# A change to a kernel

A Trainium2 kernel in raw Bass. Each change is traced through the code before it is run; then its result is given, and at the end why.

## The inputs

From the reference program:

~~~python
kernel_name = 'mk_perceiver_d2_seqx_r4_f1c90a'
~~~

The reference program's inputs, by name, type and shape:

~~~text
x: float32 [8, 64, 512]
ctx_1024: float32 [8, 1601, 256]
mask_BxS2_bf1: bool [8, 1601]
L0_xattn_Wq: float32 [512, 512]
L0_xattn_bq: float32 [512]
L0_xattn_Wk: float32 [256, 512]
L0_xattn_bk: float32 [512]
L0_xattn_Wv: float32 [256, 512]
L0_xattn_bv: float32 [512]
L0_xattn_Wkv_dca: float32 [256, 1024]
L0_xattn_bkv_dca: float32 [1024]
L0_xattn_qn_w: float32 [32]
L0_xattn_qn_b: float32 [32]
L0_xattn_kn_w: float32 [32]
L0_xattn_kn_b: float32 [32]
L0_xattn_kn_dca_w: float32 [32]
L0_xattn_kn_dca_b: float32 [32]
L0_xattn_Wo: float32 [512, 512]
L0_xattn_bo: float32 [512]
L0_attn_W_Q: float32 [16, 128, 512]
L0_attn_W_K: float32 [16, 128, 512]
L0_attn_W_V: float32 [16, 128, 512]
L0_attn_W_O: float32 [16, 512, 128]
L0_ffn_gate_w: float32 [8, 512]
L0_ffn_w_up: float32 [1408, 512]
L0_ffn_w_gate: float32 [1408, 512]
L0_ffn_w_down: float32 [512, 1408]
L0_ffn_up_A: float32 [8, 16, 512]
L0_ffn_up_B: float32 [8, 1408, 16]
L0_ffn_gate_A: float32 [8, 16, 512]
L0_ffn_gate_B: float32 [8, 1408, 16]
L0_ffn_down_A: float32 [8, 16, 1408]
L0_ffn_down_B: float32 [8, 512, 16]
L1_xattn_Wq: float32 [512, 2048]
L1_xattn_Wk: float32 [256, 1024]
L1_xattn_Wv: float32 [256, 1024]
L1_xattn_Wo: float32 [2048, 512]
L1_attn_w_qkv: float32 [2560, 512]
L1_attn_w_o: float32 [512, 2048]
L1_ffn_w_up: float32 [1024, 512]
L1_ffn_w_down: float32 [512, 1024]
~~~

## The kernel

This version passes the check below. Parts that the changes do not touch are left out, as marked.

~~~python
from contextlib import ExitStack
import numpy as np
import concourse.bass as bass
import concourse.mybir as mybir
F32 = mybir.dt.float32
F32R = mybir.dt.float32r
BF16 = mybir.dt.bfloat16
U8 = mybir.dt.uint8
U32 = mybir.dt.uint32
ALU = mybir.AluOpType
ACT = mybir.ActivationFunctionType
AX = mybir.AxisListType
P = 128
B, S, D = 8, 64, 512
# ... lines 15 to 51 left out
class Schedule:
    def __init__(self, steps):
        self.steps, self.part, self.place, self.counts = steps, None, {}, {}
    def begin(self, part):
        self.part = part
# ... lines 57 to 60 left out
    def find(self, part, step, name):
        bank, n = self.place[part, name]
        if part != "prologue":
            n = n + self.counts.get(("prologue", bank), 0) + self.counts.get(("body", bank), 0) * step
# ... lines 65 to 510 left out
def x0_main_attention(nc, c, d, ps, qT, wkv, bk, kn, ctxT, y, load_context, y_loaded, load_output):
    with Stage(nc, "x0b") as st:
# ... lines 513 to 582 left out
        apart = st.sem("apart")
# ... lines 584 to 595 left out
        with nc.Block() as block:
# ... lines 597 to 603 left out
            def _(pe):
                def make(seq, e):
# ... lines 606 to 609 left out
                    if kind == "Y":
# ... lines 611 to 614 left out
                        pe.sem_inc(apart, 1)
# ... lines 616 to 627 left out
                    if kind == "W":
# ... lines 629 to 645 left out
                    if kind == "V":
# ... lines 647 to 675 left out
                def step(part, seq, n):
# ... lines 677 to 734 left out
                    if t is not None:
# ... lines 736 to 742 left out
                        if kt == FULL:
                            pe.sem_inc(apart, 1)
# ... lines 745 to 752 left out
            def _(g_):
                def deviations(seq, half, j):
# ... lines 755 to 757 left out
                    g_.sem_inc(apart, 1)
# ... lines 759 to 764 left out
                def step(part, seq, n):
                    t = lagged(part, n, LAG_SUB)
                    if t is not None and t % KT and not (part == "last" and t >= LATE):
# ... lines 768 to 776 left out
                        g_.sem_inc(apart, 1)
# ... lines 778 to 903 left out
            def _(act):
                def take(seq, e):
# ... lines 906 to 923 left out
                    if e[0] == "W":
# ... lines 925 to 932 left out
                    if e[0] == "V":
# ... lines 934 to 1004 left out
def self_attention_0(nc, c, d):
    with Stage(nc, "a0") as st:
# ... lines 1007 to 1033 left out
        def window(h, text):
            return [(h + {"W": 1, "N": -1, "F": -1, "V": -1, "O": -2}.get(w[0], 0), w[0], int(w[1:] or 0))
                    for w in text.split()]
        FULL_WINDOW = "W0 P0 N W1 P1 O W2 P2 G F S V"
        STEPS = HA // 2 - 2
        def plan(part):
            if part == "prologue":
                return ([(0, "W", k) for k in range(3)] + window(0, "W0 P0 W1 P1 W2 P2 G S")
                        + window(1, "W0 P0 N W1 P1 W2 P2 G F S V"))
            if part == "body":
                return window(0, FULL_WINDOW) + window(1, FULL_WINDOW)
            return window(0, FULL_WINDOW) + window(1, "P0 N P1 O P2 G F S V") + window(2, "N O F V") + window(3, "O")
        sched = Schedule(STEPS)
        for part in ("prologue", "body", "last"):
# ... lines 1048 to 1064 left out
        def steps(eng, body):
            body("prologue", 0, 0)
# ... lines 1067 to 1069 left out
        with nc.Block() as block:
# ... lines 1071 to 1093 left out
            def _(pe):
# ... lines 1095 to 1103 left out
                def body(part, i, first):
                    for off, op, k in plan(part):
                        u, h = off % 2, first + off
                        nth = (i if part != "prologue" else -1) + (1 + off // 2)
                        if op in "WGPSFV":
                            out, done = wait_free(pe, part, i, (off, op, k))
                        if op == "W" and k == 0:
                            pe.wait_ge(wn_loaded[u], 48 * nth + 48)
                        if op == "G":
                            pe.wait_ge(won_loaded[u], 16 * nth + 16)
                        if op in "WG":
                            for j in range(DC):
                                src = wn[u][k][:, j * P:(j + 1) * P] if op == "W" else won[u][:, j, :]
# ... lines 1117 to 1144 left out
                        if op == "V":
# ... lines 1146 to 1151 left out
                        if op == "O":
# ... lines 1153 to 1162 left out
            def _(act):
# ... lines 1164 to 1168 left out
                def body(part, i, first):
                    for off, op, k in plan(part):
# ... lines 1171 to 1177 left out
                        if op == "W" and k == 2:
                            act.activation(wvT[u][:, :], src, ACT.Copy).then_inc(done, 1)
                        elif op == "W":
                            act.activation(wT[u][k][0][:, :], src, ACT.Copy).then_inc(wT_hi, 1)
                        if op == "G":
# ... lines 1183 to 1191 left out
                        if op == "V":
# ... lines 1193 to 1195 left out
            def _(v):
# ... lines 1197 to 1205 left out
                def body(part, i, first):
                    for off, op, k in plan(part):
                        u, h = off % 2, first + off
                        if op in "WGV":
                            if op == "W" and k == 2:
# ... lines 1211 to 1214 left out
                            hi_done, lo_done, n, (hi, lo) = {
                                "W": (wT_hi, wT_done, 2 * h + (k + 1), wT[u][k % 2]), "G": (wo_hi, wo_done, h + 1, woT[u]),
                                "V": (z_hi, z_done, h + 1, zT[u])}[op]
# ... lines 1218 to 1224 left out
                        if op == "N":
# ... lines 1226 to 1378 left out
def ffn_hidden(nc, c, d, ps, cb, mk, a0, ad, bdT):
    with Stage(nc, "fh") as st:
# ... lines 1381 to 1409 left out
        apart = st.sem("apart")
# ... lines 1411 to 1413 left out
        U, G, LOW = ps[:, 2, :], ps[:, 3, :], (ps[:, 4, :], ps[:, 5, :])
        def window(off, text):
            return [(off + {"W": 1, "w": 1, "L": 1, "l": 1, "A": -1}.get(w[0], 0), w[0], int(w[1:] or 0))
                    for w in text.split()]
        TILE = "U0 G0 W0 W1 w0 w1 U1 G1 A0 A1 L l D d"
        STEPS = (HT - 3) // 2
        assert HT == 2 * STEPS + 3
        def plan(part):
            if part == "prologue":
                return window(0, "W0 w0 W1 w1 L l") + window(1, "U0 G0 W0 W1 w0 w1 U1 G1 L l D d")
            if part == "body":
                return window(0, TILE) + window(1, TILE)
            return window(0, TILE) + window(1, "U0 G0 U1 G1 D d A0 A1") + window(2, "A0 A1")
        sched = Schedule(STEPS)
        for part in ("prologue", "body", "last"):
# ... lines 1429 to 1445 left out
        def steps(eng, body):
            body("prologue", 0, -1)
# ... lines 1448 to 1450 left out
        def nth_of_parity(part, i, off):
            return (i if part != "prologue" else -1) + (off + 1) // 2
        with nc.Block() as block:
            @block.sync
            def _(sp):
# ... lines 1456 to 1466 left out
                def reload(u, m):
                    sp.wait_ge(w_done, 3 * m - 3)
                    sp.sem_inc(apart, 1)
                    load(u, m)
                    sp.wait_ge(wd_done, m - 1)
                    sp.sem_inc(apart, 1)
# ... lines 1473 to 1481 left out
            def _(pe):
# ... lines 1483 to 1486 left out
                def body(part, i, first):
                    for off, op, k in plan(part):
                        u, h = (off + 1) % 2, first + off
                        nth = nth_of_parity(part, i, off)
                        if op in "WLD":
                            out, done = wait_free(pe, part, i, (off, op, k))
                            if op == "W" and k == 0:
# ... lines 1494 to 1496 left out
                            pe.sem_inc(apart, 1)
                            srcs = {"W": [wn[u][k][:, j * P:(j + 1) * P] for j in range(DC)],
# ... lines 1499 to 1503 left out
                        if op in "UG":
                            m = "UG".index(op)
                            bank, ready, read = ((U, u_ready, silu_done), (G, g_ready, prod_done))[m]
# ... lines 1507 to 1561 left out
            def _(g_):
                def body(part, i, first):
                    for off, op, k in plan(part):
                        u, h = (off + 1) % 2, first + off
                        if op == "G" and k == 1:
                            hi, lo = (a[:, bass.ds(h, 1), :].rearrange("p a n -> p (a n)") for a in mixed)
                            g_.wait_ge(both_done, h + 1)
                            g_.sem_inc(apart, 1)
                            g_.tensor_copy(hi, both[u][:, :]).then_inc(mixed_hi, 1)
                            g_.wait_ge(mixed_hi, h + 1)
                            g_.sem_inc(apart, 1)
# ... lines 1573 to 1575 left out
            def _(v):
# ... lines 1577 to 1585 left out
                def body(part, i, first):
                    for off, op, k in plan(part):
# ... lines 1588 to 1602 left out
                        if op == "G":
                            v.wait_ge(silu_done, 2 * h + k + 3)
                            v.wait_ge(g_ready, 2 * h + k + 1)
                            v.tensor_tensor(prod[k], silu[k], G, ALU.mult).then_inc(prod_done, 1)
                            v.wait_ge(prod_done, 2 * h + k + 3)
                            v.tensor_tensor(ch[u][k], prod[k], cb[k][:, :], ALU.mult).then_inc(ch_done, 1)
                            if k == 1:
                                v.wait_ge(ch_done, 2 * h + 2)
                                if part != "prologue":
                                    v.wait_ge(mixed_done, h)
                                    v.sem_inc(apart, 1)
# ... lines 1614 to 1659 left out
        part = lambda i: slice(i * H1 * HD1 // 4, (i + 1) * H1 * HD1 // 4)
# ... lines 1661 to 1732 left out
def x1_attention(nc, c, d, ps, qz, wkT, y, mask8, load_context, y_loaded, mask_loaded):
    with Stage(nc, "x1b") as st:
# ... lines 1735 to 1743 left out
        py = st.sb("py", [P, CC, COLS])
# ... lines 1745 to 1755 left out
        HERE = {1: ("Y", 2, 0), 3: ("Y", 2, 1), 5: ("Y", 3, 0), 6: ("Y", 3, 1), 7: ("Q", 1, 0), 8: ("Q", 1, 1)}
        AHEAD = {14: ("Q", 0, 0), 16: ("Q", 0, 1), 19: ("Y", 0, 0), 20: ("Y", 0, 1), 21: ("Y", 1, 0), 22: ("Y", 1, 1)}
# ... lines 1758 to 1765 left out
        def piece_parts(kind, i, ch):
            if kind == "Q":
# ... lines 1768 to 1770 left out
        def piece_width(kind, i):
            return COLS if kind == "Q" or QUADS1[i][1] > 1 else TAIL1
# ... lines 1773 to 1785 left out
        apart = st.sem("apart")
# ... lines 1787 to 1795 left out
        with nc.Block() as block:
# ... lines 1797 to 1905 left out
            def _(g_):
                def step(part, seq, par, n):
                    t = lagged(part, n, LAG_SUB)
                    if t is not None and t % KT:
# ... lines 1910 to 1918 left out
                        g_.sem_inc(apart, 1)
# ... lines 1920 to 2068 left out
def x1_output(nc, c, d, ps, zT):
    with Stage(nc, "x1c") as st:
        G = 2
        split_pair = lambda name, shape: [st.sb(f"{name}{i}", shape, F32R) for i in ("hi", "lo")]
        wo = [st.sb(f"wo{i}", [P, G, D]) for i in range(H1 // G)]
        w2 = [split_pair(f"w{u}", [P, G, D]) for u in range(2)]
        z2 = [split_pair(f"z{u}", [P, G, B * S]) for u in range(2)]
        loaded, projected = [st.sem(f"loaded{i}") for i in range(H1 // G)], st.sem("projected")
        w_hi, z_hi, w_done, z_done = st.sem("w_hi"), st.sem("z_hi"), st.sem("w_done"), st.sem("z_done")
        used = st.sem("used")
        with nc.Block() as block:
            @block.sync
            def _(sp):
                for i in range(H1 // G):
                    sp.dma_start(wo[i][:, :, :], d["L1_xattn_Wo"][i * G * P:(i + 1) * G * P, :]
                                 .rearrange("(h p) n -> p h n", p=P)).then_inc(loaded[i], 16)
            @block.tensor
            def _(pe):
                for i in range(H1 // G):
                    pe.wait_ge(w_done, i + 1)
                    pe.wait_ge(z_done, i + 1)
                    for t in range(T):
                        for j in range(G):
                            h = G * i + j
                            mm = matmul3(pe, ps[:, t, :], [a[:, j, t * P:(t + 1) * P] for a in z2[i % 2]],
                                         [a[:, j, :] for a in w2[i % 2]], start=(h == 0), stop=(h == H1 - 1))
                        if i == H1 // G - 1:
                            mm.then_inc(projected, 1)
                    if i < H1 // G - 1:
                        mm.then_inc(used, 1)
            @block.scalar
            def _(act):
                for i in range(H1 // G):
                    if i >= 2:
                        act.wait_ge(used, i - 1)
                    act.activation(z2[i % 2][0][:, :, :], zT[:, G * i:G * i + G, :], ACT.Copy).then_inc(z_hi, 1)
                    act.wait_ge(loaded[i], 16)
                    act.activation(w2[i % 2][0][:, :, :], wo[i][:, :, :], ACT.Copy).then_inc(w_hi, 1)
            @block.vector
            def _(v):
                for i in range(H1 // G):
                    v.wait_ge(z_hi, i + 1)
                    split(v, z2[i % 2][0][:, :, :], z2[i % 2][1][:, :, :], zT[:, G * i:G * i + G, :]).then_inc(z_done, 1)
                    v.wait_ge(w_hi, i + 1)
                    split(v, w2[i % 2][0][:, :, :], w2[i % 2][1][:, :, :], wo[i][:, :, :]).then_inc(w_done, 1)
                for t in range(T):
                    v.wait_ge(projected, t + 1)
                    v.tensor_tensor(c.X[:, t, :], c.X[:, t, :], ps[:, t, :], ALU.add)
HR, KVR, HDR = 32, 4, 64
PAIRSR = HR // KVR // 2
def self_attention_1(nc, c, d, load_after, gpsimd_after, scalar_after):
    with Stage(nc, "a1") as st:
        ps = st.psum()
        split_pair = lambda name, shape: [st.sb(f"{name}{i}", shape, F32R) for i in ("hi", "lo")]
        wn = [st.sb(f"wn{u}", [P, D]) for u in range(2)]
        won = [st.sb(f"won{u}", [P, DC, P]) for u in range(2)]
        wkvn = [st.sb(f"wkvn{k}", [HDR, D]) for k in range(2)]
        wT = [split_pair(f"wT{u}", [P, DC * P]) for u in range(2)]
        woT = [split_pair(f"woT{u}", [P, D]) for u in range(2)]
        wkT = split_pair("wkT", [P, DC, 2, HDR])
        wvT = st.sb("wvT", [P, DC, HDR])
        xT = split_pair("xT", [P, DC, B * S])
        zT = [split_pair(f"zT{u}", [P, B * S]) for u in range(2)]
        zeros = st.sb("zeros", [P, P], F32R)
        plain = [st.sb(f"plain{i}", [P, B * S]) for i in range(3)]
        straight = st.sb("straight", [P, B * S])
        crossed = st.sb("crossed", [P, B * S])
        cosine, sine = st.sb("cosine", [P, B * S]), st.sb("sine", [P, B * S])
        turn = st.sb("turn", [P, P])
        qT = [st.sb(f"qT{i}", [P, B * S]) for i in range(2)]
        kT = st.sb("kT", [P, B * S])
        vn = st.sb("vn", [P, T * HDR])
        pT = [st.sb(f"pT{u}", [P, T * P]) for u in range(2)]
        causal = st.sb("causal", [P, P])
        ln = NormTranspose(st, c, ps)
        sm = SmallSoftmax(st, HDR ** -0.5, causal[:, :].unsqueeze(1).broadcast_to([P, T, P]))
        wn_loaded = [st.sem(f"wn_loaded{u}") for u in range(2)]
        won_loaded = [st.sem(f"won_loaded{u}") for u in range(2)]
        kv_loaded, tables_loaded, zeroed = st.sem("kv_loaded"), st.sem("tables_loaded"), st.sem("zeroed")
        x_hi, x_done = st.sem("x_hi"), st.sem("x_done")
        wT_hi, wT_done = st.sem("wT_hi"), st.sem("wT_done")
        wo_hi, wo_done = st.sem("wo_hi"), st.sem("wo_done")
        kv_hi, kv_done = st.sem("kv_hi"), st.sem("kv_done")
        z_hi, z_done = st.sem("z_hi"), st.sem("z_done")
        v_done = st.sem("v_done")
        plain_done = st.sem("plain_done")
        straight_done = st.sem("straight_done")
        rotated = st.sem("rotated")
        apart = st.sem("apart")
        projected = st.sem("projected")
        full = [st.sem(f"full{i}") for i in range(4)]
        free = [st.sem(f"free{i}") for i in range(4)]
# ... lines 2161 to 2177 stand in the diff
        fills = lambda off, op, k: [] if op in "NO" else [(off, op, 0), (off, op, 1)] if op == "S" else [(off, op, k)]
        sched = Schedule(STEPS)
        for part in ("prologue", "body", "last"):
            sched.begin(part)
            fill = 0
            for entry in plan(part):
                for name in fills(*entry):
                    sched.add(name, fill % 4)
                    fill += 1
                if part == "body" and entry[1:] in (("B", 0), ("C", 0), ("A", 1)):
                    fill += 1
        def wait_free(pe, part, i, name):
            bank, n = sched.find(part, i, name)
            pe.wait_ge(free[bank], n + 1)
            return ps[:, bank, :], full[bank]
        def wait_full(eng, part, i, name):
            bank, n = sched.find(part, i, name)
            eng.wait_ge(full[bank], n + 1)
            return ps[:, bank, :], free[bank]
        def wait_copied(eng, part, i, name):
            bank, n = sched.find(part, i, name)
            eng.wait_ge(free[bank], n + 2)
        def head_no(part, i, off):
            return (i if part != "prologue" else -1) + (off + 2) // PAIRSR
        def rotation_no(part, i, off, k):
            return (1 + PAIRSR) * head_no(part, i, off) + (0 if k else 1 + (off + 2) % PAIRSR)
        def steps(eng, body):
            body("prologue", 0, -2)
            with eng.Fori(0, STEPS) as i:
                body("body", i, PAIRSR * i + 2)
            body("last", STEPS, PAIRS - 2)
        with nc.Block() as block:
            @block.sync
            def _(sp):
                w = d["L1_attn_w_qkv"]
                def load_query(u, m):
                    sp.dma_start(wn[u][:, :], w[bass.ds(m * P, P), :]).then_inc(wn_loaded[u], 16)
                def load_out(u, m):
                    sp.dma_start(won[u][:, :, :], d["L1_attn_w_o"][:, bass.ds(m * P, P)]
                                 .rearrange("(t p) n -> p t n", p=P)).then_inc(won_loaded[u], 16)
                def load_kv(g):
                    for k in range(2):
                        sp.dma_start(wkvn[k][:, :], w[bass.ds(g * HDR + (HR + KVR * k) * HDR, HDR), :]
                                     ).then_inc(kv_loaded, 16)
                def reload(u, m):
                    sp.wait_ge(wT_done, m - 1)
                    sp.sem_inc(apart, 1)
                    load_query(u, m)
                    sp.wait_ge(wo_done, m - 1)
                    sp.sem_inc(apart, 1)
                    load_out(u, m)
                load_kv(0)
                load_query(0, 0)
                for dst, src in ((turn, c.tables["turn"]), (cosine, c.tables["cosine"]), (sine, c.tables["sine"]),
                                 (causal, c.tables["causal"])):
                    sp.dma_start(dst[:, :], src).then_inc(tables_loaded, 16)
                load_query(1, 1)
                load_out(0, 0)
                load_out(1, 1)
                with sp.Fori(0, KVR - 1) as g:
                    sp.wait_ge(kv_done, 2 * g + 2)
                    sp.sem_inc(apart, 1)
                    load_kv(g + 1)
                    for j in range(PAIRSR):
                        reload(j % 2, PAIRSR * g + (j + 2))
                for j in range(2):
                    reload(j, PAIRS - 2 + j)
                load_after(sp)
            @block.gpsimd
            def _(g_):
                ln.gpsimd(g_)
                g_.wait_ge(tables_loaded, 64)
                def body(part, i, first):
                    for off, op, k in plan(part):
                        if op != "R":
                            continue
                        n = rotation_no(part, i, off, k)
                        src = plain[2 if k else off % 2]
                        g_.wait_ge(plain_done, n + 1)
                        g_.wait_ge(rotated, n + 1)
                        g_.sem_inc(apart, 1)
# ... lines 2259 to 2262 left out
            def _(pe):
# ... lines 2264 to 2273 left out
                def body(part, i, first):
                    for off, op, k in plan(part):
                        u, m, g = off % 2, first + off, head_no(part, i, off)
                        nth = (PAIRSR // 2 * i if part != "prologue" else -2) + (1 + off // 2)
# ... lines 2278 to 2280 left out
                        if op == "W":
                            pe.wait_ge(wn_loaded[u], 16 * nth + 16)
                            pe.sem_inc(apart, 1)
# ... lines 2284 to 2286 left out
                        if op == "G":
                            pe.wait_ge(won_loaded[u], 16 * nth + 16)
                            pe.sem_inc(apart, 1)
# ... lines 2290 to 2292 left out
                        if op == "A":
                            if k == 0:
                                pe.wait_ge(kv_loaded, 32 * g + 32)
                            pe.sem_inc(apart, 1)
# ... lines 2297 to 2306 left out
                                w = [a[:, :].rearrange("p (j e) -> p j e", j=DC) for a in wT[u]]
                            for j in range(DC):
                                mm = matmul3(pe, out, [a[:, j, :] for a in w], [a[:, j, :] for a in xT],
                                             start=(j == 0), stop=(j == DC - 1))
                            mm.then_inc(done, 1)
                        if op == "C":
                            pe.wait_ge(kv_done, 2 * g + 2)
                            pe.sem_inc(apart, 1)
                            for t in range(T):
                                for j in range(DC):
                                    mm = pe.matmul(out[:, t * HDR:(t + 1) * HDR], c.xT[:, j, t * P:(t + 1) * P],
                                                   wvT[:, j, :], start=(j == 0), stop=(j == DC - 1))
                            mm.then_inc(done, 1)
                        if op == "R":
                            pe.wait_ge(plain_done, rotation_no(part, i, off, k) + 1)
                            pe.matmul(out, turn[:, :], plain[2 if k else u][:, :], start=True, stop=True).then_inc(done, 1)
                        if op == "S":
                            pe.wait_ge(rotated, rotation_no(part, i, off, 0) + 2)
                            for _out, early in outs:
                                pe.sem_inc(early, 1)
                            for t in range(T):
                                for half in range(2):
                                    rows = slice(HDR * half, HDR * half + HDR)
                                    mm = pe.matmul(outs[half][0][:, t * P:(t + 1) * P], qT[u][rows, t * P:(t + 1) * P],
                                                   kT[rows, t * P:(t + 1) * P], start=True, stop=True)
                                    if t == T - 1:
                                        mm.then_inc(sm.scores_ready, 1)
                        if op == "F":
                            pe.wait_ge(sm.probs_ready, 2 * m + k + 1)
                            pe.sem_inc(apart, 1)
                            for t in range(T):
                                mm = pe.transpose(out[:, t * P:(t + 1) * P], sm.probs[k][:, t, :], c.ident[:, :])
                            mm.then_inc(done, 1)
                        if op == "V":
                            for half in range(2):
                                wait_copied(pe, part, i, (off, "F", half))
                            pe.wait_ge(v_done, g + 1)
                            pe.sem_inc(apart, 1)
                            for t in range(T):
                                for half in range(2):
                                    mm = pe.matmul(out[HDR * half:HDR * half + HDR, t * P:(t + 1) * P],
                                                   vn[:, t * HDR:(t + 1) * HDR], pT[half][:, t * P:(t + 1) * P],
                                                   start=True, stop=True)
                            mm.then_inc(done, 1)
                        if op == "O":
                            pe.wait_ge(z_done, m + 1)
                            pe.wait_ge(wo_done, m + 1)
                            final = part == "last" and off == 1
                            for t in range(T):
                                mm = matmul3(pe, ps[:, 4 + t, :], [a[:, t * P:(t + 1) * P] for a in zT[u]],
                                             [a[:, :] for a in woT[u]], start=False, stop=final, skip_group_check=True)
                                if final:
                                    mm.then_inc(projected, 1)
                steps(pe, body)
            @block.scalar
            def _(act):
                ln.scalar(act)
                for t in range(T):
                    act.wait_ge(ln.xT_done, t + 1)
                    act.activation(xT[0][:, :, t * P:(t + 1) * P], c.xT[:, :, t * P:(t + 1) * P], ACT.Copy
                                   ).then_inc(x_hi, 1)
                def body(part, i, first):
                    for off, op, k in plan(part):
                        u, m, g = off % 2, first + off, head_no(part, i, off)
                        if op in "NOR":
                            continue
                        if op == "S":
                            for half in range(2):
                                sm.scalar_exp(act, half, 2 * m + half)
                            continue
                        src, done = wait_full(act, part, i, (off, op, k))
                        if op == "W":
                            act.activation(wT[u][0][:, :], src, ACT.Copy).then_inc(wT_hi, 1)
                        if op == "G":
                            act.activation(woT[u][0][:, :], src, ACT.Copy).then_inc(wo_hi, 1)
                        if op == "A":
                            both = src[:, 0:DC * HDR].rearrange("p (j n) -> p j n", n=HDR)
                            if k == 0:
                                for half in range(2):
                                    act.activation(wkT[0][:, :, half, :], both, ACT.Copy).then_inc(kv_hi, 1)
# ... lines 2387 to 2392 stand in the diff
                        if op == "C":
                            act.activation(vn[:, :], src[:, 0:T * HDR], ACT.Copy).then_inc(done, 1)
                            wait_copied(act, part, i, (off, op, k))
                            act.sem_inc(v_done, 1)
                        if op == "F":
                            act.sem_inc(sm.probs_flipped, 1)
                            act.activation(pT[k][:, :], src, ACT.Copy).then_inc(done, 1)
                        if op == "V":
                            act.activation(zT[u][0][:, :], src, ACT.Copy).then_inc(z_hi, 1)
                steps(act, body)
                scalar_after(act)
            @block.vector
            def _(v):
                for sem in (*free, rotated):
                    v.sem_inc(sem, 1)
                v.memset(zeros[:, :].bitcast(F32), 0.0).then_inc(zeroed, 1)
                ln.vector(v)
                for t in range(T):
                    v.wait_ge(x_hi, t + 1)
                    rows = slice(t * P, (t + 1) * P)
                    split(v, xT[0][:, :, rows], xT[1][:, :, rows], c.xT[:, :, rows]).then_inc(x_done, 1)
                v.wait_ge(tables_loaded, 64)
                def body(part, i, first):
                    for off, op, k in plan(part):
                        u, m, g = off % 2, first + off, head_no(part, i, off)
                        if op in "WGV":
                            src, done = wait_full(v, part, i, (off, op, k))
                            hi_done, lo_done, (hi, lo) = {"W": (wT_hi, wT_done, wT[u]), "G": (wo_hi, wo_done, woT[u]),
                                                          "V": (z_hi, z_done, zT[u])}[op]
                            v.wait_ge(hi_done, m + 1)
                            split(v, hi[:, :], lo[:, :], src).then_inc(done, 1)
                            wait_copied(v, part, i, (off, op, k))
                            v.sem_inc(lo_done, 1)
                        if op == "A":
                            if k == 0:
                                src, done = wait_full(v, part, i, (off, op, k))
                                v.wait_ge(kv_hi, 2 * g + 2)
                                both = src[:, 0:DC * HDR].rearrange("p (j n) -> p j n", n=HDR)
                                split(v, wkT[0][:, :, 0, :], wkT[1][:, :, 0, :], both)
                                split(v, wkT[0][:, :, 1, :], wkT[1][:, :, 1, :], both).then_inc(done, 1)
                            wait_copied(v, part, i, (off, op, k))
                            v.sem_inc(kv_done, 1)
                        if op == "R":
                            n = rotation_no(part, i, off, k)
                            src, done = wait_full(v, part, i, (off, op, k))
                            v.wait_ge(rotated, n + 1)
                            v.tensor_tensor(crossed[:, :], src, sine[:, :], ALU.mult).then_inc(done, 1)
                            wait_copied(v, part, i, (off, op, k))
                            v.wait_ge(straight_done, n + 1)
                            v.tensor_tensor((kT if k else qT[u])[:, :], straight[:, :], crossed[:, :], ALU.add
                                            ).then_inc(rotated, 1)
                        if op == "S":
                            for half in range(2):
                                src, done = wait_full(v, part, i, (off, op, half))
                                sm.vector_before_exp(v, src, half, 2 * m + half, released=done)
                        if op == "N":
                            for half in range(2):
                                sm.vector_after_exp(v, half, 2 * m + half)
                steps(v, body)
                for t in range(T):
                    v.wait_ge(projected, t + 1)
                    v.tensor_tensor(c.X[:, t, :], c.X[:, t, :], ps[:, 4 + t, :], ALU.add)
HI = 1024
LEVELS = 127.0
ROUND = 1.5 * 2.0 ** 23
FLOOR = 1e-5
def self_attention_1_and_ffn(nc, c, d):
    with Stage(nc, "fw") as st:
        wn = [st.sb(f"wn{k}", [P, 4096]) for k in range(2)]
        hada = st.sb("hada", [P, P])
        signed = [st.sb(f"signed{i}", [P, 4, P], F32R) for i in range(8)]
        wsum = st.sb("wsum", [P, 2])
        scrap = st.sb("scrap", [P, 4096], BF16)
        loaded, hada_loaded = [st.sem(f"loaded{k}") for k in range(2)], st.sem("hada_loaded")
        signs_done, sums_done = st.sem("signs_done"), st.sem("sums_done")
        def load(sp):
            sp.dma_start(hada[:, :], c.tables["hadamard"]).then_inc(hada_loaded, 16)
            sp.dma_start(wn[0][:, :].rearrange("p (t n) -> p t n", n=D), d["L1_ffn_w_up"].rearrange("(t p) n -> p t n", p=P)
                         ).then_inc(loaded[0], 16)
            sp.dma_start(wn[1][:, :].rearrange("p (t n) -> p t n", n=HI), d["L1_ffn_w_down"].rearrange("(t p) n -> p t n", p=P)
# ... lines 2473 to 2489 left out
def ternary_ffn(nc, c, d, wn, signed, wsum, loaded, signs_done, sums_done, low):
    with Stage(nc, "tf") as st:
# ... lines 2492 to 2515 left out
        W, Y = ps[:, 2:4, :], ps[:, 6:8, :]
# ... lines 2517 to 2521 left out
        with nc.Block() as block:
# ... lines 2523 to 2530 left out
            def _(pe):
# ... lines 2532 to 2542 left out
                def transform(n):
# ... lines 2544 to 2559 left out
                    for o in range(2 if down else 1):
                        for j in range(8 if down else 4):
# ... lines 2562 to 2565 left out
                            pe.matmul(W[:, bank, :], x2[0][:, j, :], rhs, start=(j == 0), stop=False)
                            mm = pe.matmul(W[:, bank, :], x2[1][:, j, :], rhs, start=False, stop=(j == (7 if down else 3)))
# ... lines 2568 to 2660 left out
            def _(v):
# ... lines 2662 to 2666 left out
                def transform(n):
# ... lines 2668 to 2677 left out
                    raw = both(W) if down else W[:, ups(n) % 2, :]
# ... lines 2679 to 2776 left out
~~~

## The check

Each version is built for the chip and then run in the instruction-level simulator with its race detector on. The run must end, and the outputs must be finite and agree with the reference within bounds. A version can fail by a data race, a semaphore race, a deadlock, NaN or inf, wrong values, a read of memory that it has not written, or a refusal by the build. The simulator fills memory that was never written with NaN and refuses most reads of bytes that still belong to an earlier tile. The race detector takes semaphore waits and drains, with what follows from them, as order. Queue order serves between TensorE's matmuls and transposes, except in the row-tile case below; on another engine it does not order a compute instruction's write after an earlier compute instruction's read, whatever the distance. It also counts as data races, when nothing orders them, two engines on one PSUM bank and 32-partition quadrant, reads included; two matmuls from different row tiles of one tiling mode into one bank and quadrant; and two Pool instructions in which different Q7 cores both read or both write the same 16 partitions, the cores being counted from each operand's start partition. A wait on an engine's compute instruction covers its earlier compute instructions. Most reads of SBUF or PSUM bytes last written under another tensor's name are refused, padding included.

## Change 1, to the kernel above

~~~diff
--- before.py
+++ after.py
@@ -2161,17 +2161,17 @@
         def window(off, text):
             return [(off + {"W": 1, "Q": 1, "A": 1, "N": -1, "F": -1, "V": -1, "O": -2}.get(w[0], 0), w[0], int(w[1:] or 0))
                     for w in text.split()]
-        HEAD = "N R1 R0 W O F0 F1 G S V C Q"
-        INNER = "N R0 W O F0 F1 G S V Q"
-        TAIL = "N R0 W A0 O F0 F1 G A1 S"
+        HEAD = "N R1 R0 W O F0 F1 Q G S V C"
+        INNER = "N R0 W O F0 F1 Q G S V"
+        TAIL = ("N R0 W A0 O F0 F1 Q", "G A1 S V")
         PAIRS = KVR * PAIRSR
         STEPS = KVR - 1
         def plan(part):
             if part == "prologue":
-                return (window(1, "A0 A1 W") + window(2, "B") + window(1, "Q") + window(2, "R1 R0 W G S C Q")
-                        + window(3, "N R0 W G F0 F1 S V Q"))
+                return (window(1, "A0 A1 W") + window(2, "B") + window(1, "Q") + window(2, "R1 R0 W Q G S C")
+                        + window(3, "N R0 W F0 F1 Q G S V"))
             if part == "body":
-                return (window(0, INNER) + window(1, TAIL) + window(2, "B") + window(1, "V Q") + window(2, HEAD)
+                return (window(0, INNER) + window(1, TAIL[0]) + window(2, "B") + window(1, TAIL[1]) + window(2, HEAD)
                         + window(3, INNER))
             return (window(0, INNER) + window(1, "N R0 O F0 F1 G S V") + window(2, "N O F0 F1 V")
                     + window(3, "O"))
@@ -2387,6 +2387,11 @@
                             else:
                                 act.activation(wvT[:, :, :], both, ACT.Copy).then_inc(done, 1)
                         if op in "BQ":
+                            if op == "B" and part != "prologue":
+                                act.wait_ge(rotated, rotation_no(part, i, off, 1) - PAIRSR + 1)
+                            if op == "Q" and not (part == "prologue" and off < 4):
+                                act.wait_ge(rotated, rotation_no(part, i, off - 2, 0) + 2)
+                            act.sem_inc(apart, 1)
                             act.activation(plain[2 if op == "B" else u][:, :], src, ACT.Copy).then_inc(done, 1)
                             wait_copied(act, part, i, (off, op, k))
                             act.sem_inc(plain_done, 1)
~~~

### Trace

1. The hunks, in order.
 - Windows: in HEAD and INNER, "Q" moves ahead of "G S V". TAIL becomes a pair of strings.
 - Prologue plan: Q3 moves ahead of G2, F ahead of G3, and Q4 ahead of G3. This touches the order of fills on PSUM banks 0-3, plain[0..1] and `plain_done`.
 - Body plan: window(2,"B") now stands between TAIL[0], which ends in "Q", and TAIL[1], "G A1 S V". This touches plain[2], wkT and wvT order, and `kv_done`.
 - Scalar engine, "BQ" branch: adds waits on `rotated` and an increment of `apart` before the copy into plain.

2. Expanded plans, written as op(off). PAIRSR = 4, PAIRS = 16, STEPS = 3.
 - Prologue: A0(2) A1(2) W(2) B(2) Q(2) R1(2) R0(2) W(3) Q(3) G(2) S(2) C(2) N(2) R0(3) W(4) F0(2) F1(2) Q(4) G(3) S(3) V(2).
 - Body: N(-1) R0(0) W(1) O(-2) F0(-1) F1(-1) Q(1) G(0) S(0) V(-1) | N(0) R0(1) W(2) A0(2) O(-1) F0(0) F1(0) Q(2) | B(2) | G(1) A1(2) S(1) V(0) | N(1) R1(2) R0(2) W(3) O(0) F0(1) F1(1) Q(3) G(2) S(2) V(1) C(2) | N(2) R0(3) W(4) O(1) F0(2) F1(2) Q(4) G(3) S(3) V(2).
 - The names (off, op, k) stay unique within each part.

3. Does the bank rotation still count correctly? Body fills are 9 + 11 + 1 + 11 + 9 = 41, plus three skips = 44. Each bank's position is recorded by `sched.add(name, fill % 4)`, and `wait_free` and `wait_full` use the recorded bank and count. A moved entry therefore gets matching numbers on all engines. Every printed fill has one releasing `done`: W, G, V, A0, R and S on the vector engine; A1, B, Q, C and F on the scalar engine. The counts close.

4. New scalar waits: can one of them never be met? `rotated` starts at 1 and rises once per rotation.
 - `rotation_no` gives R1(2)=0, R0(2)=1, R0(3)=2 in the prologue. In body i it gives R0(0)=5i+3, R0(1)=5i+4, R1(2)=5i+5, R0(2)=5i+6, R0(3)=5i+7.
 - Q(4) in the prologue waits for rotation_no(off 2)+2 = 3, so R0(2) is finished. That entry is earlier in the plan.
 - Body Q(1) uses off -1: head_no = i, number 5i+2, wait 5i+4. That is the previous R0(3), which is earlier.
 - Body Q(2) waits for 5i+5, which is R0(0), earlier. Q(3) and Q(4) look back to R0(1) and R0(2), also earlier.
 - Body B waits for (5i+5)-4+1 = 5i+2, the previous R1 (number 5i), earlier.
 - None of these waits points forward. The condition `part == "prologue" and off < 4` skips only Q2 and Q3, which are the first writes of plain[0] and plain[1].

5. Write after read on plain: `rotated` for rotation n follows the vector engine's wait on the turned matmul's bank and its `straight_done` wait. Both readers of plain are thus finished, and the new waits cover the overwriting.

6. Read after write on plain: do the `plain_done` numbers still match? The scalar engine raises `plain_done` once per B or Q, in plan order. The consumers wait with the rotation number: `g_.wait_ge(plain_done, n + 1)`.
 - Prologue: B(2) makes 1, Q(2) makes 2, Q(3) makes 3, Q(4) makes 4. The needs are R1(2): 1, R0(2): 2, R0(3): 3, and body 0 R0(0): 4. These match.
 - Body i=0: Q(1) makes 5, and R0(1) has n=4 and needs 5. This matches.
 - Next comes Q(2), which makes 6, and only then B(2), which makes 7.
 - R1(2) has n=5 and needs 6. That is reached by Q(2), a write of plain[0]. R1 reads plain[2], which B(2) writes afterwards.
 - Before the change the body had B(2) and then "V Q", so B made 6 and Q made 7, in step with the numbers. The new plan swaps them. The same happens for i=1 (needs 11, met by Q(2)) and for i=2 (needs 16).

7. Does another line order B's copy before the Pool read of plain[2]? The Pool body skips everything except "R". For R1(2) at i=0 it has `g_.wait_ge(plain_done, 6)` and `g_.wait_ge(rotated, 6)`. The second needs rotations 0..4, that is R0(1) finished on the vector engine. R0(1) precedes Q(2) and B(2) in the plan and does not depend on B's copy. The printed `g_.sem_inc(apart, 1)` is not a wait. The lines after it, 2259 to 2262, are left out; the printed waits give no order with B.

8. Does TensorE have the same hole? Its R waits for the same `plain_done` count. Its bank supplies the order, however: with B at fill k, one skip follows, then G k+2, A1 k+3, a skip, S k+5 and k+6, V k+7, R1 k+8. R1 reuses B's bank, so its `wait_free` requires the release by B's scalar copy. The TensorE read is ordered, but this does not carry to Pool, which reads on its own stream. The Trainium skill states that the engines run in parallel and synchronise only through semaphores.

9. What happens at i=0: after Q(2) the scalar engine does `act.sem_inc(plain_done, 1)`, then waits for B's bank and copies into plain[2]. Pool is released at count 6, once R0(1) is rotated, and multiplies plain[2] by cosine. Write and read of plain[2] are unordered. If Pool goes first, it takes the previous group's keys.

10. B now precedes A1 in the body. If the B wait on `kv_done` asked for 2g+2, TensorE would stall, since A1 comes later on its own queue. Lines 2297 to 2306, which hold that wait, are left out. C has its own printed wait for 2g+2, which is compatible with B needing only A0's part. This stays open and carries no verdict.

11. Remaining moves: V after S keeps F before it, and C still follows V(1), so vn is overwritten only after TensorE's V. G(0) still follows O(-2) for woT. R1(2) follows S(1) on TensorE, so kT is read before the vector engine rewrites it. The printed lines show no further fault.

12. Weighing: the swapped Q(2)/B(2) count is certain from printed lines, and no printed wait orders Pool's read of plain[2] with B's copy. The race detector should report it in the first body trip, ahead of any comparison of values. A stall at B is only possible. The forecast is a data race on plain[2].

Verdict before the run: it fails with a data race (chance of passing: 5 in 100).

### Result

The version failed with a data race.

~~~text
RaceCondition: Single-core race (core 0)
WRITE(a1_plain2) without proper synchronization with prior op READ(a1_plain2) which is Pool instruction #661, but this WRITE is only synchronized with Pool instructions through #660.
Prior Instruction I-23240 :  PL TensorTensor out=[dt.float32@a1_straight_set:[[512, 128], [1, 512]]] in=[dt.float32@a1_plain2_set:[[512, 128], [1, 512]], dt.float32@a1_cosine_set:[[512, 128], [1, 512]]] op=AluOpType.mult  update:S[a1_straight_done]++1
Current Instruction I-24422 : ACT Activation out=[dt.float32@a1_plain2_set:[[512, 128], [1, 512]]] in=[dt.float32@a1_ps_set+1536:[[4096, 128], [1, 512]], 0, 1, 0] func=ActivationFunctionType.Copy  update:S[a1_free3]++1
~~~

## Trying a fix

Step 6 found it. The message's WRITE(a1_plain2), releasing free3, is B's scalar copy (body fill 15, bank 3). Pool #661 is R1's multiply, released early by Q(2)'s plain_done. B must be counted before Q(2); moving Q restores this for both R readers.

~~~diff
--- before.py
+++ after.py
@@ -2164,5 +2164,5 @@
         HEAD = "N R1 R0 W O F0 F1 Q G S V C"
         INNER = "N R0 W O F0 F1 Q G S V"
-        TAIL = ("N R0 W A0 O F0 F1 Q", "G A1 S V")
+        TAIL = ("N R0 W A0 O F0 F1", "Q G A1 S V")
         PAIRS = KVR * PAIRSR
         STEPS = KVR - 1
~~~

In body trip i, Q(1), B(2) and Q(2) now raise plain_done to 5i+5, 5i+6 and 5i+7, matching R0(1), R1(2) and R0(2). B takes fill 14 and Q fill 16; all later banks stay, and the total stays 44. B stands closer to A0, but the failed run already reached B's copy before A1, so a stall at kv_done is unlikely. A hidden fault in left-out lines remains possible. Chance of passing: 88 in 100.

The patched version passed the check.

The run confirms that counting B before Q(2) clears the reported race; the patched version was not run on a chip. The patch cures the fault and adds no wait. It gives up only Q(2)'s place ahead of B in the body, and the other moves stay. The order of B and Q(2) could stand if R1's `plain_done` wait in the body, on Pool, asked for one more; TensorE's R1 is already ordered by B's bank, as step 8 shows. That variant was not run.

## Why change 1 failed

A wait on a count stands for a given write only if the count cannot reach the awaited number before that write is done. This rule comes from the code: `plain_done` rises in scalar plan order, while its readers wait by rotation number. Before the change B preceded Q(2), so R1(2)'s count included B's copy. On a chip, not run, Pool could take the previous group's keys: the Trainium skill's overview page says that engines synchronise only through semaphores.

The trace in hindsight. Step 6 decided it by running the counter against the expanded plan. Steps 7 and 9 then showed that Pool's other printed wait, on `rotated`, gives no order with B's copy and that Pool may read first, which is the order in the message.

Step 5 is false in "the new waits cover the overwriting": B's wait, 5i+2, covers rotations through 5i, while R1(2) of the same trip, rotation 5i+5, could already have been released. Step 9 overrode it.

Step 7 set aside left-out lines; the message shows Pool's multiply by cosine with no order before B's write. Step 10's doubt about B ahead of A1 is settled for the check: the patched version keeps that order and ends.

To carry over. When a change reorders producers that share one counting semaphore, recount which producer brings each consumer's threshold, per buffer. Then check that every read that can have been released before an overwrite is ordered before it, by the overwrite's own wait or by others, and not only the previous trip's read.
